# A change to a kernel

A Trainium2 kernel in Tile for eight cores. Each change is traced through the code before it is run; then its result is given, and at the end why.

## The inputs

From the reference program:

~~~python
kernel_name = 'mk_conv_seq_d2_conv_nchw64_dc40f8'
~~~

The reference program's inputs, by name, type and shape, before any split over the cores:

~~~text
x: bfloat16 [4, 64, 80, 80]
L0_conv_mask: bfloat16 [1, 1, 80, 80]
L1_conv_mask: bfloat16 [1, 1, 80, 80]
~~~

## The kernel

This version passes the check below.

~~~python
import numpy as np
import ml_dtypes
import concourse.bass as bass
import concourse.tile as tile
from concourse import mybir
from concourse.libnrt import PhysicalAddress, get_dma_mask_from_physical, logical_to_physical_core_id
from concourse.kernels.custom_comms.operand import DstId, remote_transfer
BF = mybir.dt.bfloat16
F32 = mybir.dt.float32
ACTF = mybir.ActivationFunctionType
ALU = mybir.AluOpType
AX = mybir.AxisListType
ET = mybir.EngineType
PSUM = bass.MemoryType.PSUM
W = 41
M0 = 42
FL = 1888
NT = 13
SC = 10.0
ESC = 1e-4
GRP = [list(range(8))]
CH = [(0, 4), (4, 7), (7, 10), (10, 13)]
XO = M0 + 42
def input_shard_spec():
    return {"x": ("core_a", None, None, None)}
def _tables():
    offs = [dy * W + dx for dy in (-1, 0, 1) for dx in (-1, 0, 1)]
    band = np.zeros((3, 128, 128), np.float32)
    for k in (-1, 0, 1):
        for m in range(128):
            for d in offs:
                r = m + d - 128 * k
                if 0 <= r < 128:
                    band[k + 1, r, m] = 1.0
    valid = np.zeros((128, 14), np.float32)
    for t in range(14):
        for p in range(128):
            y, x = divmod(128 * t + p, W)
            valid[p, t] = 0.0 if (y < 40 and x < 40) else -30000.0
    flags = np.ones((8, 128, 1), np.float32)
    flags[3::4, 70:] = 0.0
    return band, valid, flags
def _route(arm, peers, per):
    ps = arm.pa.phys
    base = arm.logical - arm.logical % 8
    taken, res = 0, []
    for r in peers:
        pd = logical_to_physical_core_id(base + r, arm.node_id_4, trn_type="TRN2")
        free = get_dma_mask_from_physical(ps, pd) & ~taken
        mine = [e for e in range(16) if free >> e & 1][:per]
        assert len(mine) == per, (ps, pd, per)
        m = sum(1 << e for e in mine)
        taken |= m
        res.append((PhysicalAddress.from_phys(pd), m))
    return res
def _engines(arm, src, dst):
    base = arm.logical - arm.logical % 8
    a = logical_to_physical_core_id(base + src, arm.node_id_4, trn_type="TRN2")
    b = logical_to_physical_core_id(base + dst, arm.node_id_4, trn_type="TRN2")
    return bin(get_dma_mask_from_physical(a, b)).count("1")
def kernel(tc, ins, outs):
    nc = tc.nc
    x = ins["x"]
    out = outs[0]
    band_np, valid_np, flags_np = _tables()
    d_id = nc.inline_tensor(np.eye(128).astype(ml_dtypes.bfloat16))
    d_cst = nc.inline_tensor(np.concatenate([valid_np, band_np[0], band_np[1], band_np[2]], axis=1).astype(np.float32))
    d_flag = nc.inline_tensor(flags_np.reshape(8 * 128, 1))
    pid = nc.partition_id()
    q = pid % 4
    with tc.tile_pool(name="const", bufs=1) as cp, \
         tc.tile_pool(name="img", bufs=1) as ip, \
         tc.tile_pool(name="small", bufs=2) as sp, \
         tc.tile_pool(name="pg", bufs=3, space=PSUM) as pg, \
         tc.tile_pool(name="po", bufs=1, space=PSUM) as po, \
         tc.tile_pool(name="pm", bufs=2, space=PSUM) as pm, \
         tc.manual_schedule():
        def rows41(ap, r0, n):
            return ap[:, M0 + W * r0: M0 + W * (r0 + n)].rearrange("p (a b) -> p a b", b=W)
        XX = ip.tile([128, 2, 40, 80], BF, name="XX")
        nc.sync.dma_start(XX[0:64, 0, 0:20], x[0, :, 0:40:2, :])
        nc.scalar.dma_start(XX[0:64, 0, 20:40], x[0, :, 40:80:2, :])
        nc.scalar.preload_act_table_set("natural_log_exp_and_others")
        identB = cp.tile([128, 128], BF, name="identB")
        nc.gpsimd.dma_start(identB[:], d_id[:, :])
        C = cp.tile([128, 398], F32, name="C")
        nc.gpsimd.dma_start(C[:], d_cst[:, :])
        flag = cp.tile([128, 1], F32, name="flag")
        nc.gpsimd.dma_start(flag[:], d_flag[bass.ds(pid * 128, 128), :])
        vbias = C[:, 0:14]
        bandF = [C[:, 14 + 128 * k:142 + 128 * k] for k in range(3)]
        PBs = [[ip.tile([128, FL], BF, name=f"PB{b}{v}") for v in range(2)] for b in range(2)]
        FFs = [ip.tile([128, 4, FL], BF, name=f"FF{b}") for b in range(2)]
        bTs = [ip.tile([128, 14, 2, 128], BF, name=f"bT{b}") for b in range(2)]
        As = [ip.tile([128, 13, 12, 42], BF, name=f"A{b}") for b in range(2)]
        Bs = [ip.tile([128, 14, 462], BF, name=f"B{b}") for b in range(2)]
        Ds = [ip.tile([128, 14, 462], BF, name=f"D{b}") for b in range(2)]
        Rs = [ip.tile([128, 11, 42], BF, name=f"R{b}") for b in range(2)]
        PLs = [ip.tile([128, 2, 451], BF, name=f"PL{b}") for b in range(2)]
        def zero_pb(e, b, v):
            P_ = PBs[b][v]
            e.memset(P_[:, 0:M0 + W], 0.0)
            e.memset(P_[:, M0 + 40 * W:FL], 0.0)
            c = 40 if v == 1 else 0
            e.memset(rows41(P_[:], 1, 39)[:, :, c:c + 1], 0.0)
        def zero_ff(e, b):
            e.memset(FFs[b][64:128, 0, FL - 1:FL], 0.0)
            e.memset(FFs[b][64:128, 1, FL - 41:FL], 0.0)
        zero_pb(nc.vector, 0, 1)
        zero_ff(nc.vector, 0)
        ones32 = cp.tile([128, 32], BF, name="ones32")
        nc.vector.memset(ones32[:], 1.0)
        onesb = cp.tile([128, 128], BF, name="onesb")
        nc.vector.memset(onesb[:], 1.0)
        eighth = cp.tile([128, 1], BF, name="eighth")
        nc.vector.memset(eighth[:], 0.125)
        zero_pb(nc.vector, 1, 1)
        zero_ff(nc.vector, 1)
        zero_pb(nc.gpsimd, 0, 0)
        zero_pb(nc.gpsimd, 1, 0)
        def zero_a(b):
            nc.gpsimd.memset(As[b][:, :, 0, :], 0.0)
            nc.gpsimd.memset(As[b][:, :, 1:12, 0:1], 0.0)
            nc.gpsimd.memset(As[b][:, :, 1:12, 41:42], 0.0)
        def zero_n(b):
            nc.gpsimd.memset(Rs[b][:], 0.0)
            nc.gpsimd.memset(Bs[b][0:41, 0, :], 0.0)
            nc.gpsimd.memset(Bs[b][:, 13, :], 0.0)
            nc.gpsimd.memset(Ds[b][0:1, 0, :], 0.0)
            nc.gpsimd.memset(PLs[b][:], 0.0)
        def dei(eng, b, v, h, r0, n):
            P_ = PBs[b][v]
            eng(rows41(P_[64 * h:64 * h + 64], r0 + h, n)[:, :, (1 - v):(1 - v) + 40], XX[64 * h:64 * h + 64, b, r0:r0 + n, (1 - v):80:2])
        xs = [None, None]
        Zps = [None, None]
        def PF(b, dq):
            FF, PB, bT = FFs[b], PBs[b], bTs[b]
            f = PB[1][0:64]
            dq.dma_start(FF[64:128, 0, 0:FL - 1], PB[1][0:64, 1:FL])
            dq.dma_start(FF[64:128, 1, 0:FL - W], PB[1][0:64, W:FL])
            dq.dma_start(FF[0:64, 2, bass.ds(q * 410 + XO, 451)], PB[1][0:64, bass.ds(q * 410 + XO, 451)])
            nc.gpsimd.tensor_copy(FF[0:64, 1], f)
            C2 = sp.tile([128, 16], F32, name="C2")
            nc.vector.memset(C2[:], 0.0)
            sq = sp.tile([128, 14, 64], F32, name="sq")
            pts = []
            for h in range(2):
                pt = pm.tile([128, 8, 128], BF, name="pt", tag="pm")
                pts.append(pt)
                lo, hi = 7 * h, 7 * h + 7
                for t in range(lo, hi):
                    nc.tensor.transpose(pt[:, t - lo, 0:64], PB[1][0:64, M0 + 128 * t:M0 + 128 * t + 128], identB[0:64, 0:64])
                nc.scalar.activation(sq[:, lo:hi], pt[:, 0:7, 0:64], ACTF.Square)
                if h == 1:
                    nc.vector.tensor_copy(FF[0:64, 0], f)
                yield
            for h in range(2):
                lo, hi = 7 * h, 7 * h + 7
                nc.vector.reduce_sum(C2[:, 1 + lo:1 + hi], sq[:, lo:hi], axis=AX.X)
                nc.scalar.copy(bT[:, lo:hi, 1, 0:64], pts[h][:, 0:7, 0:64])
                yield
            pn = pm.tile([128, 512], F32, name="pn", tag="pm")
            for k in range(3):
                nc.tensor.matmul(pn[:, 0:14], bandF[k], C2[:, k:k + 14], start=(k == 0), stop=(k == 2))
            yield
            n2 = sp.tile([128, 14], F32, name="n2")
            nc.vector.tensor_scalar(n2[:], pn[:, 0:14], ESC * ESC, None, op0=ALU.max)
            y0 = sp.tile([128, 14], F32, name="y0")
            nc.scalar.activation(y0[:], n2[:], ACTF.Ln)
            nc.scalar.activation(y0[:], y0[:], ACTF.Exp, scale=-0.5)
            nc.scalar.copy(FF[0:64, 3], f)
            yield
            ta = sp.tile([128, 14], F32, name="ta")
            nc.vector.scalar_tensor_tensor(ta[:], n2[:], -0.5, y0[:], op0=ALU.mult, op1=ALU.mult)
            nc.vector.tensor_tensor(ta[:], ta[:], y0[:], op=ALU.mult)
            nc.vector.scalar_tensor_tensor(y0[:], ta[:], 1.5, y0[:], op0=ALU.add, op1=ALU.mult)
            xn = sp.tile([128, 14], F32, name="xn")
            nc.vector.tensor_tensor(xn[:], n2[:], y0[:], op=ALU.mult)
            sl = sp.tile([128, 14], F32, name="sl")
            xhl = sp.tile([128, 4, 14], BF, name="xhl")
            nc.vector.tensor_copy(xhl[:, 0], xn[:])
            nc.vector.tensor_copy(xhl[:, 2:4], xn[:].unsqueeze(1).broadcast_to([128, 2, 14]))
            nc.vector.tensor_tensor(xhl[:, 1], xn[:], xhl[:, 0], op=ALU.subtract)
            nc.vector.tensor_scalar(sl[:], y0[:], SC, None, op0=ALU.mult)
            xs[b] = sl
            yield
            xp = pm.tile([56, 1024], BF, name="xp", tag="pm")
            nc.tensor.transpose(xp[:, 0:128], xhl[:].rearrange("p a b -> p (a b)"), identB[:])
            xr = sp.tile([56, 2, 128], BF, name="xr")
            nc.vector.tensor_scalar(xr[:, 1, :], xp[:, 0:128], -1.0, None, op0=ALU.mult)
            nc.vector.tensor_copy(xr[:, 0, :], xp[:, 0:128])
            dq.dma_start(FF[64:67, 3, XO:XO + 1792].rearrange("r (t f) -> r t f", f=128), xr[0:42, 1, :])
            dq.dma_start(FF[64:67, 2, XO:XO + 1792].rearrange("r (t f) -> r t f", f=128), xr[14:56, 0, :])
        def PR(b):
            PB, bT = PBs[b], bTs[b]
            for v in (1, 0):
                p0 = 64 if v else 0
                for h in range(2):
                    pt = pm.tile([128, 8, 128], BF, name="pt", tag="pm")
                    lo, hi = 7 * h, 7 * h + 7
                    for t in range(lo, hi):
                        nc.tensor.transpose(pt[:, t - lo, p0:128], PB[v][p0:128, M0 + 128 * t:M0 + 128 * t + 128], identB[p0:128, p0:128])
                    nc.scalar.copy(bT[:, lo:hi, v, p0:128], pt[:, 0:7, p0:128])
                    yield
        def zsum(b, t0, t1):
            for t in range(t0, t1):
                gq = t % 4
                nc.tensor.matmul(Zps[b][32 * gq:32 * gq + 32, 0:440].rearrange("p (a b) -> p a b", b=40), ones32[:], As[b][:, t, 1:12, 1:41], start=(t < 4), stop=(t >= 9), skip_group_check=True)
        def G(b):
            FF, A = FFs[b], As[b]
            def mv(i, off, K=128):
                a = FF[0:K, i, bass.ds(q * 410 + (M0 + off), 451)]
                return a.rearrange("p (a b) -> p a b", b=W)[:, :, 0:40]
            for t in range(NT):
                P = pg.tile([128, 512], F32, name="P")
                Pv = P[:, 0:440].rearrange("p (a b) -> p a b", b=40)
                for i, dy in enumerate((-1, 0, 1)):
                    off = dy * W - 1
                    nc.tensor.matmul(Pv, FF[:, 0, M0 + 128 * t + off:M0 + 128 * t + off + 128], mv(0, off), start=(i == 0), stop=False)
                yield
                off = -W + 1
                nc.tensor.matmul(Pv, FF[:, 1, M0 + 128 * t + off:M0 + 128 * t + off + 128], mv(1, off), start=False, stop=False)
                nc.tensor.matmul(Pv, FF[0:67, 3, XO + 128 * t:XO + 128 * t + 128], mv(2, 42, 67), start=False, stop=True)
                nc.scalar.activation(A[:, t, 1:12, 1:41], Pv, ACTF.Exp, bias=vbias[:, t:t + 1], scale=xs[b][:, t:t + 1])
                if t == 5:
                    Zps[b] = pg.tile([128, 512], F32, name="Zp", tag="z", bufs=1)
                if t in (5, 9):
                    zsum(b, t - 5, t - 1)
                yield
        def N(b, yq, wq):
            A, B, D, R = As[b], Bs[b], Ds[b], Rs[b]
            zsum(b, 8, 13)
            yield
            Zh = sp.tile([128, 440], BF, name="Zh")
            nc.scalar.copy(Zh[:], Zps[b][:, 0:440])
            yield
            zt = pm.tile([128, 512], F32, name="zt", tag="pm")
            for g in range(4):
                nc.tensor.matmul(zt[0:110, g:g + 1], Zh[:, 110 * g:110 * g + 110], eighth[:], start=True, stop=True)
            rz = sp.tile([110, 4], F32, name="rz")
            nc.vector.tensor_scalar(rz[:], zt[0:110, 0:4], 1e-20, None, op0=ALU.add)
            rc = sp.tile([110, 4], BF, name="rc")
            with nc.allow_low_precision("softmax normaliser in bf16 like the weights"):
                nc.vector.reciprocal(rc[:], rz[:])
            nc.vector.tensor_scalar(rc[:, 3:4], rc[:, 3:4], flag[0:110, 0:1], None, op0=ALU.mult)
            dg = sp.tile([110, 4, 110], BF, name="dg")
            nc.vector.tensor_tensor(dg[:], identB[0:110, 0:110].unsqueeze(1).broadcast_to([110, 4, 110]), rc[:].unsqueeze(2).broadcast_to([110, 4, 110]), op=ALU.mult)
            yield
            Rp = pm.tile([128, 512], F32, name="Rp", tag="pm")
            nc.tensor.matmul(Rp[:, 0:440], onesb[0:110, :], dg[:].rearrange("p a b -> p (a b)"), start=True, stop=True)
            nc.scalar.copy(R[:, :, 1:41], Rp[:, 0:440].rearrange("p (a b) -> p a b", b=40))
            yield
            Af = A[:].rearrange("p t a b -> p t (a b)")
            Rf = R[:].rearrange("p a b -> p (a b)")
            for (t0, t1) in CH:
                nc.vector.tensor_tensor(Af[:, t0:t1, 42:504], Af[:, t0:t1, 42:504], Rf.unsqueeze(1).broadcast_to([128, t1 - t0, 462]), op=ALU.mult)
                nc.sync.dma_start(B[41:128, t0:t1, :], Af[0:87, t0:t1, 0:462])
                yq.dma_start(B[0:41, t0 + 1:t1 + 1, :], Af[87:128, t0:t1, 0:462])
                yield
            for (t0, t1) in CH:
                nc.vector.tensor_tensor(Af[:, t0:t1, 42:504], Af[:, t0:t1, 42:504], B[:, t0:t1, :], op=ALU.add)
                nc.sync.dma_start(D[1:128, t0:t1, 1:462], Af[0:127, t0:t1, 42:503])
                wq.dma_start(D[0:1, t0 + 1:t1 + 1, 1:462], Af[127:128, t0:t1, 42:503])
                if t1 == 13:
                    wq.dma_start(D[1:17, 13, 1:462], B[0:16, 13, 0:461])
                yield
            for (t0, t1) in CH:
                nc.vector.tensor_tensor(Af[:, t0:t1, 43:504], Af[:, t0:t1, 43:504], D[:, t0:t1, 1:462], op=ALU.add)
                if t1 == 13:
                    nc.vector.tensor_tensor(D[0:17, 13, 1:462], D[0:17, 13, 1:462], B[0:17, 13, 1:462], op=ALU.add)
                yield
        def GM(b, O, vs):
            bT, A, D = bTs[b], As[b], Ds[b]
            for t in range(14):
                K = 128 if t < 13 else 17
                T = A[0:K, t, 1:12, :] if t < 13 else D[0:K, 13, :].rearrange("p (a b) -> p a b", b=42)
                for v in vs:
                    nc.tensor.matmul(O[v][:, 0:451].rearrange("p (a b) -> p a b", b=W), bT[0:K, t, v, :], T[:, :, 1:42], start=(t == 0), stop=(t == 13))
                yield
        def newO():
            return [po.tile([128, 512], F32, name=f"O{v}") for v in range(2)]
        def pl_copy(O, PL, v, p0, p1, eng):
            c = 1 - v
            src = O[v][p0:p1, 0:451].rearrange("p (a b) -> p a b", b=W)[:, :, c:c + 40]
            dst = PL[p0:p1, v, :].rearrange("p (a b) -> p a b", b=W)[:, :, c:c + 40]
            if eng is nc.vector:
                eng.tensor_copy(dst, src)
            else:
                eng.copy(dst, src)
        def EX(b):
            PL, PB = PLs[b], PBs[b]
            O = newO()
            with tc.collective(replica_groups=GRP, shared_outs=[PB[0][:], PB[1][:]], sems=3, stream=("x", b)) as cc:
                def send(k, parts):
                    for arm in tc.SwitchCoreId([ET.Pool], n=512):
                        rank = arm.logical % 8
                        g, qq = rank // 4, rank % 4
                        rt = _route(arm, [4 * g + i for i in range(4)] * len(parts), 4 // len(parts))
                        tr = []
                        for i, (v, h) in enumerate(parts):
                            j0 = 1 if (h or qq) else 0
                            j1 = 10 if (qq == 3 and not h) else 11
                            n = W * (j1 - j0)
                            o = M0 + W * (10 * qq + j0)
                            for pa, m in rt[4 * i:4 * i + 4]:
                                tr.append(remote_transfer(dst_ids=[DstId(rid=pa.rid, pnc=pa.pnc)], dma_engine_mask=m, remote_sem=cc.sems[k].sem, src=PL[64 * h:64 * h + 64, v, W * j0:W * j1], dst=PB[v][64 * h:64 * h + 64, o:o + n]))
                        cc.remote_dma_fused(tr)
                    cc.wait_inc(cc.sems[k], 16, acquire=[PB[v][64 * h:64 * h + 64] for v, h in parts])
                yield
                yield from GM(b, O, (1,))
                pl_copy(O, PL, 1, 0, 64, nc.scalar)
                send(0, [(1, 0)])
                yield
                yield from GM(b, O, (0,))
                pl_copy(O, PL, 1, 64, 128, nc.vector)
                pl_copy(O, PL, 0, 0, 128, nc.scalar)
                send(1, [(1, 1)])
                send(2, [(0, 0), (0, 1)])
                yield
        def FIN(b):
            O = newO()
            yield from GM(b, O, (0, 1))
            Y = sp.tile([64, 22, 80], BF, name="Y")
            for v in range(2):
                for h in range(2):
                    src = O[v][64 * h:64 * h + 64, 0:451].rearrange("p (a b) -> p a b", b=W)[:, :, (1 - v):(1 - v) + 40]
                    (nc.scalar.copy if v else nc.vector.tensor_copy)(Y[:, (1 - h):22:2, (1 - v):80:2], src)
            OUT = XX[:].rearrange("p b a c -> p (b a c)")
            with tc.collective(replica_groups=GRP, shared_outs=[XX[:]], sems=1, stream=("f", b)) as cc:
                for arm in tc.SwitchCoreId([ET.Pool], n=512):
                    rank = arm.logical % 8
                    g, qq = rank // 4, rank % 4
                    ((pa, m),) = _route(arm, [0], _engines(arm, rank, 0))
                    lo = 1 if qq == 0 else 2
                    hi = 21 if qq == 3 else 22
                    y0 = 20 * qq - 1 + lo
                    cc.remote_dma_fused([remote_transfer(dst_ids=[DstId(rid=pa.rid, pnc=pa.pnc)], dma_engine_mask=m, remote_sem=cc.sems[0].sem, src=Y[:].rearrange("p a b -> p (a b)")[:, lo * 80:hi * 80], dst=OUT[64 * g:64 * g + 64, y0 * 80:(y0 + hi - lo) * 80])])
                    if rank == 0:
                        cc.wait_inc(cc.sems[0], sum(_engines(arm, r, 0) for r in range(8)), acquire=[XX[:]])
            yield
        def store(b, eng):
            for g in range(2):
                eng.dma_start(out[2 * g + b].rearrange("c a e -> c (a e)"), XX[64 * g:64 * g + 64].rearrange("p b a c -> p (b a c)"))
        def drain(g):
            for _ in g:
                pass
        def step(g, n=1):
            for _ in range(n):
                if next(g, 0) == 0:
                    return
        def weave(main, plan):
            i = 0
            for _ in main:
                for fn in plan.get(i, ()):
                    fn()
                i += 1
            for k in sorted(plan):
                if k >= i:
                    for fn in plan[k]:
                        fn()
        def adv(g, n=1):
            return lambda: step(g, n)
        nc.sync.dma_start(XX[0:64, 1], x[1, :, 0:80:2, :])
        dei(nc.vector.tensor_copy, 0, 1, 0, 0, 20)
        dei(nc.scalar.copy, 0, 1, 0, 20, 20)
        pf0 = PF(0, nc.sync)
        pf1 = PF(1, nc.sync)
        pr0 = PR(0)
        pr1 = PR(1)
        step(pf0, 5)
        dei(nc.vector.tensor_copy, 1, 1, 0, 0, 40)
        step(pf0, 2)
        drain(pf0)
        nc.sync.dma_start(XX[64:128, 0], x[0, :, 1:80:2, :])
        nc.sync.dma_start(XX[64:128, 1], x[1, :, 1:80:2, :])
        zero_a(0)
        step(pf1, 1)
        zero_a(1)
        zero_n(0)
        zero_n(1)
        p = {1: [adv(pf1)], 3: [adv(pf1)], 4: [adv(pf1)],
             5: [lambda: dei(nc.vector.tensor_copy, 0, 1, 1, 0, 40)],
             6: [adv(pf1), lambda: dei(nc.vector.tensor_copy, 0, 0, 0, 0, 40)],
             8: [adv(pf1)], 10: [adv(pf1)], 12: [adv(pf1), lambda: dei(nc.vector.tensor_copy, 0, 0, 1, 0, 40)],
             14: [adv(pr0)], 17: [adv(pr0)], 18: [lambda: dei(nc.vector.tensor_copy, 1, 1, 1, 0, 40)], 20: [adv(pr0)],
             21: [lambda: dei(nc.vector.tensor_copy, 1, 0, 0, 0, 40)], 23: [adv(pr0)], 24: [lambda: dei(nc.vector.tensor_copy, 1, 0, 1, 0, 40)]}
        weave(G(0), p)
        drain(pf1)
        drain(pr0)
        def gplan(n, extra=None):
            p = {2: [adv(n)], 3: [adv(n)], 4: [adv(n)], 6: [adv(n)]}
            for i in range(12):
                p.setdefault(8 + i + i // 3, []).append(adv(n))
            for k, v in (extra or {}).items():
                p.setdefault(k, []).extend(v)
            return p
        n0 = N(0, nc.scalar, nc.gpsimd)
        weave(G(1), gplan(n0, {5: [adv(pr1)], 11: [adv(pr1)], 15: [adv(pr1)], 19: [adv(pr1)]}))
        drain(n0)
        drain(pr1)
        n1 = N(1, nc.scalar, nc.gpsimd)
        pf0 = PF(0, nc.gpsimd)
        ex0 = EX(0)
        step(ex0, 6)
        step(n1)
        step(ex0, 5)
        step(n1)
        step(ex0, 3)
        step(n1)
        step(ex0, 2)
        step(ex0, 4)
        step(n1)
        drain(ex0)
        step(n1)
        step(n1)
        step(pf0)
        step(n1)
        step(pf0)
        step(n1)
        step(pf0, 2)
        step(n1)
        step(pf0)
        step(pf0)
        step(n1)
        step(pf0)
        step(n1)
        drain(pf0)
        step(n1)
        ex1 = EX(1)
        step(n1)
        step(ex1, 5)
        step(n1)
        step(ex1, 3)
        step(n1)
        step(ex1, 3)
        drain(n1)
        drain(ex1)
        pf1 = PF(1, nc.gpsimd)
        pr0 = PR(0)
        pr1 = PR(1)
        weave(G(0), {4: [adv(pf1)], 5: [adv(pf1)], 6: [adv(pf1)], 7: [adv(pf1)], 9: [adv(pf1)], 11: [adv(pf1)], 13: [adv(pf1)], 15: [adv(pf1)],
                     16: [adv(pr0)], 18: [adv(pr0)], 20: [adv(pr0)], 22: [adv(pr0)]})
        drain(pf1)
        drain(pr0)
        n0 = N(0, nc.scalar, nc.gpsimd)
        weave(G(1), gplan(n0, {5: [adv(pr1)], 11: [adv(pr1)], 15: [adv(pr1)], 19: [adv(pr1)]}))
        drain(n0)
        drain(pr1)
        n1 = N(1, nc.scalar, nc.gpsimd)
        f0 = FIN(0)
        step(f0, 3)
        step(n1, 2)
        step(f0, 4)
        step(n1, 2)
        drain(f0)
        step(n1, 6)
        store(0, nc.scalar)
        step(n1, 3)
        f1 = FIN(1)
        step(f1, 4)
        step(n1)
        step(f1, 3)
        step(n1)
        step(f1, 3)
        drain(n1)
        drain(f1)
        store(1, nc.sync)
~~~

## The check

Each version is built for the chip and then run in the instruction-level simulator with its race detector on. The run must end, and the outputs must be finite and agree with the reference within bounds. A version can fail by a data race, a semaphore race, a deadlock, NaN or inf, wrong values, a read of memory that it has not written, or a refusal by the build. The simulator fills memory that was never written with NaN and refuses most reads of bytes that still belong to an earlier tile. Tile gives a tile its slot at its first write; tiles of one tag take their slots in the order in which the code first writes them, while other ready work may be reordered; a deadlock over slots is found when the kernel is built. The race detector takes semaphore waits and drains, with what follows from them, as order. Queue order serves between TensorE's matmuls and transposes, except in the row-tile case below; on another engine it does not order a compute instruction's write after an earlier compute instruction's read, whatever the distance. It also counts as data races, when nothing orders them, two engines on one PSUM bank and 32-partition quadrant, reads included; two matmuls from different row tiles of one tiling mode into one bank and quadrant; and two Pool instructions in which different Q7 cores both read or both write the same 16 partitions, the cores being counted from each operand's start partition. A wait on an engine's compute instruction covers its earlier compute instructions. Most reads of SBUF or PSUM bytes last written under another tensor's name are refused, padding included.

## Change 1, to the kernel above

~~~diff
--- before.py
+++ after.py
@@ -19,7 +19,8 @@
 SC = 10.0
 ESC = 1e-4
 GRP = [list(range(8))]
-CH = [(0, 4), (4, 7), (7, 10), (10, 13)]
+CH = [(0, 7), (7, 13)]
+SEG = [(0, 6), (6, 11)]
 XO = M0 + 42
 def input_shard_spec():
     return {"x": ("core_a", None, None, None)}
@@ -38,7 +39,7 @@
             y, x = divmod(128 * t + p, W)
             valid[p, t] = 0.0 if (y < 40 and x < 40) else -30000.0
     flags = np.ones((8, 128, 1), np.float32)
-    flags[3::4, 70:] = 0.0
+    flags[3::4, 60:] = 0.0
     return band, valid, flags
 def _route(arm, peers, per):
     ps = arm.pa.phys
@@ -78,6 +79,7 @@
         def rows41(ap, r0, n):
             return ap[:, M0 + W * r0: M0 + W * (r0 + n)].rearrange("p (a b) -> p a b", b=W)
         XX = ip.tile([128, 2, 40, 80], BF, name="XX")
+        YO = [XX, ip.tile([128, 2, 40, 80], BF, name="XX2")]
         nc.sync.dma_start(XX[0:64, 0, 0:20], x[0, :, 0:40:2, :])
         nc.scalar.dma_start(XX[0:64, 0, 20:40], x[0, :, 40:80:2, :])
         nc.scalar.preload_act_table_set("natural_log_exp_and_others")
@@ -202,18 +204,22 @@
                         nc.tensor.transpose(pt[:, t - lo, p0:128], PB[v][p0:128, M0 + 128 * t:M0 + 128 * t + 128], identB[p0:128, p0:128])
                     nc.scalar.copy(bT[:, lo:hi, v, p0:128], pt[:, 0:7, p0:128])
                     yield
-        def zsum(b, t0, t1):
+        def zsum(b, s_, t0, t1):
+            r0, r1 = SEG[s_]
+            n = 40 * (r1 - r0)
             for t in range(t0, t1):
                 gq = t % 4
-                nc.tensor.matmul(Zps[b][32 * gq:32 * gq + 32, 0:440].rearrange("p (a b) -> p a b", b=40), ones32[:], As[b][:, t, 1:12, 1:41], start=(t < 4), stop=(t >= 9), skip_group_check=True)
-        def G(b):
+                nc.tensor.matmul(Zps[b][32 * gq:32 * gq + 32, 0:n].rearrange("p (a b) -> p a b", b=40), ones32[:], As[b][:, t, 1 + r0:1 + r1, 1:41], start=(t < 4), stop=(t >= 9), skip_group_check=True)
+        def G(b, s_):
             FF, A = FFs[b], As[b]
+            r0, r1 = SEG[s_]
+            nr = r1 - r0
             def mv(i, off, K=128):
-                a = FF[0:K, i, bass.ds(q * 410 + (M0 + off), 451)]
+                a = FF[0:K, i, bass.ds(q * 410 + (M0 + off + W * r0), W * nr)]
                 return a.rearrange("p (a b) -> p a b", b=W)[:, :, 0:40]
             for t in range(NT):
                 P = pg.tile([128, 512], F32, name="P")
-                Pv = P[:, 0:440].rearrange("p (a b) -> p a b", b=40)
+                Pv = P[:, 0:40 * nr].rearrange("p (a b) -> p a b", b=40)
                 for i, dy in enumerate((-1, 0, 1)):
                     off = dy * W - 1
                     nc.tensor.matmul(Pv, FF[:, 0, M0 + 128 * t + off:M0 + 128 * t + off + 128], mv(0, off), start=(i == 0), stop=False)
@@ -221,68 +227,79 @@
                 off = -W + 1
                 nc.tensor.matmul(Pv, FF[:, 1, M0 + 128 * t + off:M0 + 128 * t + off + 128], mv(1, off), start=False, stop=False)
                 nc.tensor.matmul(Pv, FF[0:67, 3, XO + 128 * t:XO + 128 * t + 128], mv(2, 42, 67), start=False, stop=True)
-                nc.scalar.activation(A[:, t, 1:12, 1:41], Pv, ACTF.Exp, bias=vbias[:, t:t + 1], scale=xs[b][:, t:t + 1])
-                if t == 5:
+                nc.scalar.activation(A[:, t, 1 + r0:1 + r1, 1:41], Pv, ACTF.Exp, bias=vbias[:, t:t + 1], scale=xs[b][:, t:t + 1])
+                if t == 6:
                     Zps[b] = pg.tile([128, 512], F32, name="Zp", tag="z", bufs=1)
-                if t in (5, 9):
-                    zsum(b, t - 5, t - 1)
-                yield
-        def N(b, yq, wq):
+                if t in (6, 10):
+                    zsum(b, s_, t - 6, t - 2)
+                yield
+        def N(b, s_, yq, wq, mq=None):
             A, B, D, R = As[b], Bs[b], Ds[b], Rs[b]
-            zsum(b, 8, 13)
-            yield
-            Zh = sp.tile([128, 440], BF, name="Zh")
-            nc.scalar.copy(Zh[:], Zps[b][:, 0:440])
+            mq = mq or nc.sync
+            r0, r1 = SEG[s_]
+            nr = r1 - r0
+            w = 20 * nr
+            zsum(b, s_, 8, 13)
+            yield
+            Zh = sp.tile([128, 2 * w], BF, name=f"Zh{s_}")
+            nc.scalar.copy(Zh[:], Zps[b][:, 0:2 * w])
             yield
             zt = pm.tile([128, 512], F32, name="zt", tag="pm")
-            for g in range(4):
-                nc.tensor.matmul(zt[0:110, g:g + 1], Zh[:, 110 * g:110 * g + 110], eighth[:], start=True, stop=True)
-            rz = sp.tile([110, 4], F32, name="rz")
-            nc.vector.tensor_scalar(rz[:], zt[0:110, 0:4], 1e-20, None, op0=ALU.add)
-            rc = sp.tile([110, 4], BF, name="rc")
+            for g in range(2):
+                nc.tensor.matmul(zt[0:w, g:g + 1], Zh[:, w * g:w * g + w], eighth[:], start=True, stop=True)
+            rz = sp.tile([w, 2], F32, name=f"rz{s_}")
+            nc.vector.tensor_scalar(rz[:], zt[0:w, 0:2], 1e-20, None, op0=ALU.add)
+            rc = sp.tile([w, 2], BF, name=f"rc{s_}")
             with nc.allow_low_precision("softmax normaliser in bf16 like the weights"):
                 nc.vector.reciprocal(rc[:], rz[:])
-            nc.vector.tensor_scalar(rc[:, 3:4], rc[:, 3:4], flag[0:110, 0:1], None, op0=ALU.mult)
-            dg = sp.tile([110, 4, 110], BF, name="dg")
-            nc.vector.tensor_tensor(dg[:], identB[0:110, 0:110].unsqueeze(1).broadcast_to([110, 4, 110]), rc[:].unsqueeze(2).broadcast_to([110, 4, 110]), op=ALU.mult)
+            if r1 == 11:
+                nc.vector.tensor_scalar(rc[:, 1:2], rc[:, 1:2], flag[0:w, 0:1], None, op0=ALU.mult)
+            dg = sp.tile([w, 2, w], BF, name=f"dg{s_}")
+            nc.vector.tensor_tensor(dg[:], identB[0:w, 0:w].unsqueeze(1).broadcast_to([w, 2, w]), rc[:].unsqueeze(2).broadcast_to([w, 2, w]), op=ALU.mult)
             yield
             Rp = pm.tile([128, 512], F32, name="Rp", tag="pm")
-            nc.tensor.matmul(Rp[:, 0:440], onesb[0:110, :], dg[:].rearrange("p a b -> p (a b)"), start=True, stop=True)
-            nc.scalar.copy(R[:, :, 1:41], Rp[:, 0:440].rearrange("p (a b) -> p a b", b=40))
+            nc.tensor.matmul(Rp[:, 0:2 * w], onesb[0:w, :], dg[:].rearrange("p a b -> p (a b)"), start=True, stop=True)
+            nc.scalar.copy(R[:, r0:r1, 1:41], Rp[:, 0:2 * w].rearrange("p (a b) -> p a b", b=40))
             yield
             Af = A[:].rearrange("p t a b -> p t (a b)")
             Rf = R[:].rearrange("p a b -> p (a b)")
+            a0, a1 = 42 * (1 + r0), 42 * (1 + r1)
+            d0, d1 = 42 * r0, 42 * r1
+            y0 = 0 if r0 == 0 else 42 * (r0 + 1)
+            y1 = 42 * (r1 + 1) if r1 < 11 else 462
             for (t0, t1) in CH:
-                nc.vector.tensor_tensor(Af[:, t0:t1, 42:504], Af[:, t0:t1, 42:504], Rf.unsqueeze(1).broadcast_to([128, t1 - t0, 462]), op=ALU.mult)
-                nc.sync.dma_start(B[41:128, t0:t1, :], Af[0:87, t0:t1, 0:462])
-                yq.dma_start(B[0:41, t0 + 1:t1 + 1, :], Af[87:128, t0:t1, 0:462])
+                nc.vector.tensor_tensor(Af[:, t0:t1, a0:a1], Af[:, t0:t1, a0:a1], Rf[:, d0:d1].unsqueeze(1).broadcast_to([128, t1 - t0, d1 - d0]), op=ALU.mult)
+                mq.dma_start(B[41:128, t0:t1, y0:y1], Af[0:87, t0:t1, y0:y1])
+                yq.dma_start(B[0:41, t0 + 1:t1 + 1, y0:y1], Af[87:128, t0:t1, y0:y1])
                 yield
             for (t0, t1) in CH:
-                nc.vector.tensor_tensor(Af[:, t0:t1, 42:504], Af[:, t0:t1, 42:504], B[:, t0:t1, :], op=ALU.add)
-                nc.sync.dma_start(D[1:128, t0:t1, 1:462], Af[0:127, t0:t1, 42:503])
-                wq.dma_start(D[0:1, t0 + 1:t1 + 1, 1:462], Af[127:128, t0:t1, 42:503])
+                nc.vector.tensor_tensor(Af[:, t0:t1, a0:a1], Af[:, t0:t1, a0:a1], B[:, t0:t1, d0:d1], op=ALU.add)
+                mq.dma_start(D[1:128, t0:t1, d0 + 1:d1], Af[0:127, t0:t1, a0:a1 - 1])
+                wq.dma_start(D[0:1, t0 + 1:t1 + 1, d0 + 1:d1], Af[127:128, t0:t1, a0:a1 - 1])
                 if t1 == 13:
-                    wq.dma_start(D[1:17, 13, 1:462], B[0:16, 13, 0:461])
+                    wq.dma_start(D[1:17, 13, d0 + 1:d1], B[0:16, 13, d0:d1 - 1])
                 yield
             for (t0, t1) in CH:
-                nc.vector.tensor_tensor(Af[:, t0:t1, 43:504], Af[:, t0:t1, 43:504], D[:, t0:t1, 1:462], op=ALU.add)
+                nc.vector.tensor_tensor(Af[:, t0:t1, a0 + 1:a1], Af[:, t0:t1, a0 + 1:a1], D[:, t0:t1, d0 + 1:d1], op=ALU.add)
                 if t1 == 13:
-                    nc.vector.tensor_tensor(D[0:17, 13, 1:462], D[0:17, 13, 1:462], B[0:17, 13, 1:462], op=ALU.add)
-                yield
-        def GM(b, O, vs):
+                    nc.vector.tensor_tensor(D[0:17, 13, d0 + 1:d1], D[0:17, 13, d0 + 1:d1], B[0:17, 13, d0 + 1:d1], op=ALU.add)
+                yield
+        def GM(b, s_, O, vs):
             bT, A, D = bTs[b], As[b], Ds[b]
+            r0, r1 = SEG[s_]
             for t in range(14):
                 K = 128 if t < 13 else 17
                 T = A[0:K, t, 1:12, :] if t < 13 else D[0:K, 13, :].rearrange("p (a b) -> p a b", b=42)
                 for v in vs:
-                    nc.tensor.matmul(O[v][:, 0:451].rearrange("p (a b) -> p a b", b=W), bT[0:K, t, v, :], T[:, :, 1:42], start=(t == 0), stop=(t == 13))
+                    nc.tensor.matmul(O[v][:, W * r0:W * r1].rearrange("p (a b) -> p a b", b=W), bT[0:K, t, v, :], T[:, r0:r1, 1:42], start=(t == 0), stop=(t == 13))
                 yield
         def newO():
             return [po.tile([128, 512], F32, name=f"O{v}") for v in range(2)]
-        def pl_copy(O, PL, v, p0, p1, eng):
+        def pl_copy(O, PL, v, s_, p0, p1, eng):
             c = 1 - v
-            src = O[v][p0:p1, 0:451].rearrange("p (a b) -> p a b", b=W)[:, :, c:c + 40]
-            dst = PL[p0:p1, v, :].rearrange("p (a b) -> p a b", b=W)[:, :, c:c + 40]
+            r0, r1 = SEG[s_]
+            src = O[v][p0:p1, W * r0:W * r1].rearrange("p (a b) -> p a b", b=W)[:, :, c:c + 40]
+            dst = PL[p0:p1, v, W * r0:W * r1].rearrange("p (a b) -> p a b", b=W)[:, :, c:c + 40]
             if eng is nc.vector:
                 eng.tensor_copy(dst, src)
             else:
@@ -291,56 +308,74 @@
             PL, PB = PLs[b], PBs[b]
             O = newO()
             with tc.collective(replica_groups=GRP, shared_outs=[PB[0][:], PB[1][:]], sems=3, stream=("x", b)) as cc:
-                def send(k, parts):
+                def send(k, s_, parts):
+                    r0, r1 = SEG[s_]
+                    per = 4 // len(parts)
                     for arm in tc.SwitchCoreId([ET.Pool], n=512):
                         rank = arm.logical % 8
                         g, qq = rank // 4, rank % 4
-                        rt = _route(arm, [4 * g + i for i in range(4)] * len(parts), 4 // len(parts))
+                        rt = _route(arm, [4 * g + i for i in range(4)] * len(parts), per)
                         tr = []
                         for i, (v, h) in enumerate(parts):
-                            j0 = 1 if (h or qq) else 0
-                            j1 = 10 if (qq == 3 and not h) else 11
+                            j0 = max(r0, 1 if (h or qq) else 0)
+                            j1 = min(r1, 10 if (qq == 3 and not h) else 11)
                             n = W * (j1 - j0)
                             o = M0 + W * (10 * qq + j0)
                             for pa, m in rt[4 * i:4 * i + 4]:
                                 tr.append(remote_transfer(dst_ids=[DstId(rid=pa.rid, pnc=pa.pnc)], dma_engine_mask=m, remote_sem=cc.sems[k].sem, src=PL[64 * h:64 * h + 64, v, W * j0:W * j1], dst=PB[v][64 * h:64 * h + 64, o:o + n]))
                         cc.remote_dma_fused(tr)
-                    cc.wait_inc(cc.sems[k], 16, acquire=[PB[v][64 * h:64 * h + 64] for v, h in parts])
-                yield
-                yield from GM(b, O, (1,))
-                pl_copy(O, PL, 1, 0, 64, nc.scalar)
-                send(0, [(1, 0)])
-                yield
-                yield from GM(b, O, (0,))
-                pl_copy(O, PL, 1, 64, 128, nc.vector)
-                pl_copy(O, PL, 0, 0, 128, nc.scalar)
-                send(1, [(1, 1)])
-                send(2, [(0, 0), (0, 1)])
+                    return 4 * len(parts) * per
+                yield
+                yield from GM(b, 0, O, (1, 0))
+                pl_copy(O, PL, 1, 0, 0, 128, nc.scalar)
+                pl_copy(O, PL, 0, 0, 0, 128, nc.vector)
+                n0 = send(0, 0, [(1, 0), (1, 1), (0, 0), (0, 1)])
+                yield
+                yield from GM(b, 1, O, (1,))
+                pl_copy(O, PL, 1, 1, 0, 64, nc.scalar)
+                n1 = send(1, 1, [(1, 0)])
+                yield
+                yield from GM(b, 1, O, (0,))
+                pl_copy(O, PL, 1, 1, 64, 128, nc.vector)
+                pl_copy(O, PL, 0, 1, 0, 128, nc.scalar)
+                cc.wait_inc(cc.sems[0], n0, acquire=[PB[v][64 * h:64 * h + 64] for v, h in [(1, 0), (1, 1), (0, 0), (0, 1)]])
+                cc.wait_inc(cc.sems[1], n1, acquire=[PB[1][0:64]])
+                n2 = send(2, 1, [(1, 1), (0, 0), (0, 1)])
+                cc.wait_inc(cc.sems[2], n2, acquire=[PB[v][64 * h:64 * h + 64] for v, h in [(1, 1), (0, 0), (0, 1)]])
                 yield
         def FIN(b):
             O = newO()
-            yield from GM(b, O, (0, 1))
             Y = sp.tile([64, 22, 80], BF, name="Y")
-            for v in range(2):
-                for h in range(2):
-                    src = O[v][64 * h:64 * h + 64, 0:451].rearrange("p (a b) -> p a b", b=W)[:, :, (1 - v):(1 - v) + 40]
-                    (nc.scalar.copy if v else nc.vector.tensor_copy)(Y[:, (1 - h):22:2, (1 - v):80:2], src)
-            OUT = XX[:].rearrange("p b a c -> p (b a c)")
-            with tc.collective(replica_groups=GRP, shared_outs=[XX[:]], sems=1, stream=("f", b)) as cc:
-                for arm in tc.SwitchCoreId([ET.Pool], n=512):
-                    rank = arm.logical % 8
-                    g, qq = rank // 4, rank % 4
-                    ((pa, m),) = _route(arm, [0], _engines(arm, rank, 0))
-                    lo = 1 if qq == 0 else 2
-                    hi = 21 if qq == 3 else 22
-                    y0 = 20 * qq - 1 + lo
-                    cc.remote_dma_fused([remote_transfer(dst_ids=[DstId(rid=pa.rid, pnc=pa.pnc)], dma_engine_mask=m, remote_sem=cc.sems[0].sem, src=Y[:].rearrange("p a b -> p (a b)")[:, lo * 80:hi * 80], dst=OUT[64 * g:64 * g + 64, y0 * 80:(y0 + hi - lo) * 80])])
-                    if rank == 0:
-                        cc.wait_inc(cc.sems[0], sum(_engines(arm, r, 0) for r in range(8)), acquire=[XX[:]])
-            yield
+            OUT = YO[b][:].rearrange("p b a c -> p (b a c)")
+            def ycopy(s_):
+                r0, r1 = SEG[s_]
+                for v in range(2):
+                    for h in range(2):
+                        src = O[v][64 * h:64 * h + 64, W * r0:W * r1].rearrange("p (a b) -> p a b", b=W)[:, :, (1 - v):(1 - v) + 40]
+                        (nc.scalar.copy if v else nc.vector.tensor_copy)(Y[:, 2 * r0 + (1 - h):2 * r1:2, (1 - v):80:2], src)
+            with tc.collective(replica_groups=GRP, shared_outs=[YO[b][:]], sems=2, stream=("f", b)) as cc:
+                def send(s_):
+                    r0, r1 = SEG[s_]
+                    for arm in tc.SwitchCoreId([ET.Pool], n=512):
+                        rank = arm.logical % 8
+                        g, qq = rank // 4, rank % 4
+                        ((pa, m),) = _route(arm, [0], _engines(arm, rank, 0))
+                        lo = max(2 * r0, 1 if qq == 0 else 2)
+                        hi = min(2 * r1, 21 if qq == 3 else 22)
+                        y0 = 20 * qq - 1 + lo
+                        cc.remote_dma_fused([remote_transfer(dst_ids=[DstId(rid=pa.rid, pnc=pa.pnc)], dma_engine_mask=m, remote_sem=cc.sems[s_].sem, src=Y[:].rearrange("p a b -> p (a b)")[:, lo * 80:hi * 80], dst=OUT[64 * g:64 * g + 64, y0 * 80:(y0 + hi - lo) * 80])])
+                        if rank == 0 and s_ == 1:
+                            for k in range(2):
+                                cc.wait_inc(cc.sems[k], sum(_engines(arm, r, 0) for r in range(8)), acquire=[YO[b][:]])
+                yield
+                for s_ in range(2):
+                    yield from GM(b, s_, O, (0, 1))
+                    ycopy(s_)
+                    send(s_)
+                    yield
         def store(b, eng):
             for g in range(2):
-                eng.dma_start(out[2 * g + b].rearrange("c a e -> c (a e)"), XX[64 * g:64 * g + 64].rearrange("p b a c -> p (b a c)"))
+                eng.dma_start(out[2 * g + b].rearrange("c a e -> c (a e)"), YO[b][64 * g:64 * g + 64].rearrange("p b a c -> p (b a c)"))
         def drain(g):
             for _ in g:
                 pass
@@ -384,84 +419,109 @@
              8: [adv(pf1)], 10: [adv(pf1)], 12: [adv(pf1), lambda: dei(nc.vector.tensor_copy, 0, 0, 1, 0, 40)],
              14: [adv(pr0)], 17: [adv(pr0)], 18: [lambda: dei(nc.vector.tensor_copy, 1, 1, 1, 0, 40)], 20: [adv(pr0)],
              21: [lambda: dei(nc.vector.tensor_copy, 1, 0, 0, 0, 40)], 23: [adv(pr0)], 24: [lambda: dei(nc.vector.tensor_copy, 1, 0, 1, 0, 40)]}
-        weave(G(0), p)
+        weave(G(0, 0), p)
         drain(pf1)
+        NSTEP = [1, 3, 5, 8, 12, 15, 27, 30, 44, 47]
+        def put(p, base, steps, fn):
+            for o in steps:
+                p.setdefault(base + o, []).append(fn)
+        def stream(segs, p):
+            i = 0
+            for gen in segs:
+                for _ in gen:
+                    for fn in p.pop(i, ()):
+                        fn()
+                    i += 1
+            for k in sorted(p):
+                for fn in p.pop(k):
+                    fn()
+        def chain(*gs):
+            for g in gs:
+                yield from g
+        def layer(b0_extra, b1_extra, nxt):
+            pass
+        S = nc.sync
+        P_ = nc.gpsimd
+        n00, n01 = N(0, 0, S, P_), N(0, 1, S, P_)
+        n10, n11 = N(1, 0, S, P_), N(1, 1, nc.scalar, nc.scalar)
+        ex0 = EX(0)
+        p = {}
+        put(p, 0, NSTEP, adv(n00))
+        put(p, 26, NSTEP, adv(n01))
+        put(p, 52, NSTEP, adv(n10))
+        put(p, 6, [0], adv(pr0))
+        put(p, 8, [0], adv(pr0))
+        put(p, 14, [0, 4], adv(pr0))
+        put(p, 33, [0, 4, 8, 12], adv(pr1))
+        put(p, 52, [0], adv(ex0, 16))
+        stream([G(0, 1), G(1, 0), G(1, 1)], {k: v for k, v in p.items() if k < 78})
+        drain(n01)
         drain(pr0)
-        def gplan(n, extra=None):
-            p = {2: [adv(n)], 3: [adv(n)], 4: [adv(n)], 6: [adv(n)]}
-            for i in range(12):
-                p.setdefault(8 + i + i // 3, []).append(adv(n))
-            for k, v in (extra or {}).items():
-                p.setdefault(k, []).extend(v)
-            return p
-        n0 = N(0, nc.scalar, nc.gpsimd)
-        weave(G(1), gplan(n0, {5: [adv(pr1)], 11: [adv(pr1)], 15: [adv(pr1)], 19: [adv(pr1)]}))
-        drain(n0)
         drain(pr1)
-        n1 = N(1, nc.scalar, nc.gpsimd)
         pf0 = PF(0, nc.gpsimd)
-        ex0 = EX(0)
-        step(ex0, 6)
-        step(n1)
+        ex1 = EX(1)
+        step(n11, 1)
+        step(ex0, 4)
+        step(n11, 1)
+        step(ex0, 2)
+        step(n11, 1)
+        step(ex0, 4)
+        step(n11, 1)
         step(ex0, 5)
-        step(n1)
-        step(ex0, 3)
-        step(n1)
-        step(ex0, 2)
-        step(ex0, 4)
-        step(n1)
+        step(n11, 2)
+        drain(n10)
         drain(ex0)
-        step(n1)
-        step(n1)
+        step(ex1, 3)
         step(pf0)
-        step(n1)
+        step(ex1, 2)
         step(pf0)
-        step(n1)
+        step(ex1, 2)
+        step(n11)
+        step(ex1, 2)
+        step(pf0)
+        step(n11)
+        step(ex1, 2)
+        step(pf0)
+        step(ex1, 2)
         step(pf0, 2)
-        step(n1)
-        step(pf0)
-        step(pf0)
-        step(n1)
-        step(pf0)
-        step(n1)
+        step(ex1, 3)
         drain(pf0)
-        step(n1)
-        ex1 = EX(1)
-        step(n1)
-        step(ex1, 5)
-        step(n1)
-        step(ex1, 3)
-        step(n1)
-        step(ex1, 3)
-        drain(n1)
+        drain(n11)
+        step(ex1, 15)
         drain(ex1)
         pf1 = PF(1, nc.gpsimd)
         pr0 = PR(0)
         pr1 = PR(1)
-        weave(G(0), {4: [adv(pf1)], 5: [adv(pf1)], 6: [adv(pf1)], 7: [adv(pf1)], 9: [adv(pf1)], 11: [adv(pf1)], 13: [adv(pf1)], 15: [adv(pf1)],
-                     16: [adv(pr0)], 18: [adv(pr0)], 20: [adv(pr0)], 22: [adv(pr0)]})
-        drain(pf1)
-        drain(pr0)
-        n0 = N(0, nc.scalar, nc.gpsimd)
-        weave(G(1), gplan(n0, {5: [adv(pr1)], 11: [adv(pr1)], 15: [adv(pr1)], 19: [adv(pr1)]}))
-        drain(n0)
+        p = {}
+        put(p, 4, [0, 1, 2, 3, 5, 7, 9, 11], adv(pf1))
+        put(p, 18, [0, 2, 4, 6], adv(pr0))
+        n00, n01 = N(0, 0, S, P_), N(0, 1, S, P_)
+        n10, n11 = N(1, 0, S, P_), N(1, 1, nc.scalar, P_)
+        put(p, 26, NSTEP, adv(n00))
+        put(p, 52, NSTEP, adv(n01))
+        put(p, 78, NSTEP, adv(n10))
+        put(p, 59, [0, 4, 8, 12], adv(pr1))
+        f0 = FIN(0)
+        put(p, 78, [0], adv(f0, 16))
+        stream([G(0, 0), G(0, 1), G(1, 0), G(1, 1)], {k: v for k, v in p.items() if k < 104})
+        drain(n01)
         drain(pr1)
-        n1 = N(1, nc.scalar, nc.gpsimd)
-        f0 = FIN(0)
+        step(n11, 1)
+        step(f0, 4)
+        step(n11, 1)
+        step(f0, 2)
+        step(n11, 1)
+        step(f0, 2)
+        step(n11, 1)
         step(f0, 3)
-        step(n1, 2)
-        step(f0, 4)
-        step(n1, 2)
+        step(n11, 2)
+        drain(n10)
         drain(f0)
-        step(n1, 6)
+        f1 = FIN(1)
+        step(n11, 1)
+        step(f1, 8)
+        step(n11, 1)
+        drain(n11)
+        drain(f1)
         store(0, nc.scalar)
-        step(n1, 3)
-        f1 = FIN(1)
-        step(f1, 4)
-        step(n1)
-        step(f1, 3)
-        step(n1)
-        step(f1, 3)
-        drain(n1)
-        drain(f1)
         store(1, nc.sync)
~~~

### Trace

1. The diff in order.
 - `CH` goes from four chunks to two, `SEG` splits the 11 rows into 0–6 and 6–11, and flags cut at 60.
 - `YO = [XX, XX2]` adds a 12,800-byte tile per partition.
 - `zsum`, `G`, `N` and `GM` take a segment (A, B, D, R, Zps, Zh, zt, dg, Rp, O).
 - `pl_copy` and `EX` take a segment: sem 0 carries four parts, sem 1 one, sem 2 three.
 - `FIN` sends two segments on two semaphores into `YO[b]`, and `store` reads `YO[b]`.
 - The schedule becomes `stream` and `put`, with `NSTEP` of 10 entries.

2. Space. PSUM: pg 3, z 1, po 2 and pm 2 make 8 banks, as before. SBUF: images 25,600, PB 15,104, FF 30,208, bT 14,336, A 26,208, B and D 51,744, R 1,848, PL 3,608 and constants about 2,200 come to about 171 KB. The small pool adds about 20 KB. That is well under 208 KiB.

3. Is the normaliser cut right? Segment 0 has nr=6, w=120 and 240 columns. Segment 1 has nr=5, w=100 and 200 columns. Row 10 is columns 160–199, which is group 1, positions 60–99. `flags[3::4, 60:]` with `rc[:, 1:2]` hits exactly these, and only when `r1 == 11`. Closed.

4. Do the segment edges of A, B and D hold? Segment 0 has a0=42, a1=294, d0=0, d1=252, y0=0, y1=294. Segment 1 has a0=294, a1=504, d0=252, d1=462, y0=294, y1=462. B columns 0–293 come from segment 0 and 294–461 from segment 1. Segment 1's add reads B 252–293, copied from A row 6 after the multiply and before segment 0's add, as needed. D column 252 is skipped, but it is column 0 of row 6, and `T[:, r0:r1, 1:42]` never reads column 0. The last tile's `B[0:16, 13, d0:d1 - 1]` starts at 252, already filled. Chunk (0,7) writes `B[0:41, 1:8]`, and t=0 comes from `zero_n`. This closes.

5. Is Zp replaced too early? `G` takes a new Zp at t=6, near trip 13 of a segment. `NSTEP` runs `zsum` at +1 and the Zh copy at +3, so the old Zp is last read before the next one is written. In `zsum`, t=0–3 start the four quadrants at t==6, 4–7 run at t==10, and 8–12 in `N`. All 13 are summed once.

6. Does every generator reach its needs? `N` has 4+2+2+2=10 yields, matching `NSTEP`. In layer one n00 ends at trip 47, and ex0's 16 steps run at 52 (one entry, 14 GM trips, one send). n01 ends at 73. n10 gets six steps before the filter `k < 78`, and `drain(n10)` precedes n11's seventh step, because n11 had 1+1+1+1+2=6. In layer two f0 runs at 78, after n00 ends at 73, and n01 ends at 99. The order holds.

7. Could pm slots lock? `PF` holds two `pt` tiles from its first two steps until steps 3 and 4. For pf0 between those steps only ex1 (tag O) and n11's seventh step run, and neither takes a pm tile. For pf1 the steps are at 4–7, and pr0 starts at 18. No cycle.

8. Do O's two segments spoil each other? The second segment's start matmul clears written bits of the bank, not data, as the Trainium skill's PSUM page states. Segment 0 was finished by then, and Tile orders the same-bank copy against the later matmuls.

9. Are the exchange counts right? Sem 0: 4 senders × 4 parts × 1 engine = 16. Sem 1: 4×1×4 = 16. Sem 2: `per` = 4//3 = 1, so 4×3×1 = 12, and `n2` is 12. Each semaphore is waited on once, after this core's sends 0 and 1, so peers do not block each other. Rows: s0 sends j0 up to 6, s1 sends 6 to 10 or 11, a full partition of the old range. `_route` needs 16 single engines; the masks are not printed, and the old code drew 16 in total as well.

10. Do FIN's rows cover the image? For qq=0: lo=1, hi=12 gives rows 0–10, then lo=12, hi=22 gives 11–20. For qq=3, segment 1: y0=71 and 9 rows reach 79. Y rows 0–11 and 12–21 are all written before their sends. Rank 0 receives both partition halves of `YO[b]` in full and waits on both semaphores.

11. Who writes XX2, on each core, before `store(1, nc.sync)` reads it? The name appears in `YO`, in OUT, in the shared outs, in the wait and in `store`. There is no memset and no local load. Its writes are the remote transfers, and all go to one peer: `_route(arm, [0], ...)`, rank 0. The wait is under `if rank == 0 and s_ == 1`. `store` has no rank condition: `YO[b][64 * g:64 * g + 64]` is read on all eight cores. On ranks 1–7 XX2 therefore has no writer at all.

12. Does something close this as before? Previously `store(1)` read XX, whose four quarters were all loaded from `x` on every core, so the other ranks stored stale but written bytes. For b=0 that remains true. For b=1 each of ranks 1–7 reads two 64-partition halves of 12,800 bytes per partition that were never written, and the simulator holds NaN there. The NaN then lands in `out[1]` and `out[3]` of those cores. Whether the other cores' outputs are compared is not printed; the old ones held input images, so values there are evidently not compared. A rule against unwritten reads does not depend on that comparison.

13. Weighing. Segment arithmetic, slots, semaphores and schedule close. The one fault is the read of XX2 on ranks 1–7, certain on every schedule, late in the run. It should show as a read of unwritten memory, with NaN in outputs as its other face. The doubt is whether ranks other than 0 are held to it.

Verdict before the run: it reads memory that it has not written, or goes out of bounds (chance of passing: 32 in 100).

### Result

The version read memory that it had not written, or went out of bounds.

~~~text
concourse.bass_interp.WorkerFailure: Worker process crashed during simulation: 2 (exit code 1), 3 (exit code 1), 4 (exit code 1), 5 (exit code 1), 6 (exit code 1), 7 (exit code 1), 8 (exit code 1)
Worker 2 raised RuntimeError: Attempt to read data for sbuf tensor XX2_125 (id: 7) accessed memory that's uninitialized
(The other workers' errors are in this exception's `raised`, and on stderr.)
~~~

## Trying a fix

Steps 11 and 12 already found this. The read refused on workers 2 to 8, likely ranks 1 to 7 counted from one, is `store(1, nc.sync)` on `XX2_125`, the tile named "XX2". A repair has to give that tile a local write on every core.

~~~diff
--- before.py
+++ after.py
@@ -414,4 +414,5 @@
         zero_n(0)
         zero_n(1)
+        nc.gpsimd.memset(YO[1][:], 0.0)
         p = {1: [adv(pf1)], 3: [adv(pf1)], 4: [adv(pf1)],
              5: [lambda: dei(nc.vector.tensor_copy, 0, 1, 1, 0, 40)],
~~~

The memset covers all 12,800 bytes of every partition, so the store on ranks 1 to 7 reads zeros. On rank 0 the peers overwrite it; the tile stands in `shared_outs`, as XX did with its earlier local loads, so their writes should come after it. It adds no space and no semaphore count. What remains is a race or wrong value that the crash hid; the segment arithmetic and slot order recount well. Chance of passing: 88 in 100.

The patched version passed the check.

The run confirms that giving XX2 local bytes ends the refusal and that nothing else fails; it was not run on a chip. The patch only quiets the check: ranks 1–7 now store unused zeros, and nothing of the change is lost. "A repair has to give that tile a local write on every core" is false: rank 0 needed none, and a store of `YO[1]` on rank 0 alone would also remove the read (not run). Reading the refusal onto workers 3 to 8 was a guess; only worker 2's error is printed.

## Why change 1 failed

The rule against unwritten reads comes from the check: a core may store only bytes that it has written or received. Before the change, `store` read a tile that every core had filled from `x`.

On a chip the failing read would probably only object in the checker: those cores would store leftover bytes into outputs that, judging by the versions that pass with input images or zeros there, are not held to the reference (not run).

The trace in hindsight. The forecast was right. Step 11 decided it.

Step 7 is false in "only ex1 (tag O) and n11's seventh step run": n11's eighth step also runs before pf0's fourth. It is an add and takes no `pm` tile, so the conclusion stands.

Step 9's "so peers do not block each other" gives the wrong reason: `wait_inc` by default only declares a count and holds no engine, wherever it stands.

Step 12's "The NaN then lands" did not occur; the read was refused first. Step 13's doubt is settled: ranks other than 0 are held to the unwritten-read rule, and zeros stored there pass. Step 9's engine masks rested on unprinted lines; the patched version built and passed.

To carry over. When a buffer that every core loads is replaced by a fresh tile filled only by remote writes to one rank, check that every read of it on the other ranks has a local writer there or is confined to the rank that receives.
